# A change to a kernel

A Trainium2 kernel in Tile for eight cores. Each change is traced through the code before it is run; then its result is given, and at the end why.

## The inputs

From the reference program:

~~~python
kernel_name = 'mk_decoder_postln_d1_seqx_r4_e9d6dc'
~~~

The reference program's inputs, by name, type and shape, before any split over the cores:

~~~text
x: bfloat16 [8, 112, 256]
ctx_1024: bfloat16 [8, 375, 256]
L0_attn_qkv_w: bfloat16 [768, 256]
L0_attn_qkv_b: bfloat16 [768]
L0_attn_proj_w: bfloat16 [256, 256]
L0_attn_proj_b: bfloat16 [256]
L0_xattn_ln_gamma: bfloat16 [256]
L0_xattn_ln_beta: bfloat16 [256]
L0_xattn_w_q: bfloat16 [256, 1024]
L0_xattn_w_kv: bfloat16 [256, 2048]
L0_xattn_w_out: bfloat16 [1024, 256]
L0_xattn_b_out: bfloat16 [256]
L0_xattn_gate: bfloat16 [1]
L0_ffn_gate_w: bfloat16 [256, 8]
L0_ffn_ew1: bfloat16 [8, 256, 512]
L0_ffn_ew2: bfloat16 [8, 256, 512]
L0_ffn_ew3: bfloat16 [8, 512, 256]
L0_ffn_sw1: bfloat16 [256, 512]
L0_ffn_sw2: bfloat16 [256, 512]
L0_ffn_sw3: bfloat16 [512, 256]
~~~

## The kernel

This version passes the check below.

~~~python
import math
import numpy as np
import ml_dtypes
import concourse.bass as bass
import concourse.tile as tile
from concourse import mybir
BF = mybir.dt.bfloat16
F32 = mybir.dt.float32
F32R = mybir.dt.float32r
I32 = mybir.dt.int32
ACT = mybir.ActivationFunctionType
ALU = mybir.AluOpType
AX = mybir.AxisListType
ET = mybir.EngineType
EPS = 1e-5
LNEXP = "natural_log_exp_and_others"
SILU = "silu_and_others"
N = 112
HD = 16
KB = 125
P_CAP = 2.0**120
L_SCALE = 2.0**-64
RL_MAX = 35.0
RL_MIN = -80.0
O_MAX = 2.0**96
R_LIM = 1e30
def input_shard_spec():
    return {"ctx_1024": (("core_a", "core_b", "hbm"), None, None)}
def _consts():
    ident = np.eye(128, dtype=np.float32)
    perm = np.zeros((128, 160), np.float32)
    for t in range(2):
        for h in range(2):
            for d in range(16):
                r = h * 16 + d
                perm[t * 32 + r, t * 64 + r] = 1.0
                if d < 8:
                    perm[t * 32 + r + 8, t * 64 + 32 + r] = -1.0
                else:
                    perm[t * 32 + r - 8, t * 64 + 32 + r] = 1.0
    for i in range(32):
        perm[64 + i, 128 + i] = 1.0
    iota = np.tile(np.arange(8, dtype=np.float32)[None, :], (128, 1))
    inv = 1.0 / 10000.0 ** (np.arange(0, HD, 2, dtype=np.float32) / HD)
    fr = np.arange(N, dtype=np.float32)[:, None] * inv[None, :]
    emb = np.concatenate([fr, fr], axis=-1)
    cos = np.tile(np.cos(emb).T, (8, 1))
    sin = np.tile(np.sin(emb).T, (8, 1))
    m0 = ((np.arange(128) % 32) < 16).astype(np.float32)[:, None]
    cb = np.concatenate([ident, perm, iota], axis=1).astype(ml_dtypes.bfloat16)
    cf = np.concatenate([cos, sin, m0, 1.0 - m0], axis=1).astype(np.float32)
    return cb, cf
def kernel(tc, ins, outs):
    nc = tc.nc
    out = outs[0]
    cb_np, cf_np = _consts()
    cb_d = nc.inline_tensor(cb_np, name="cbf")
    cf_d = nc.inline_tensor(cf_np, name="cff")
    V, A, T, G = nc.vector, nc.scalar, nc.tensor, nc.gpsimd
    from contextlib import ExitStack
    with ExitStack() as es:
        P = es.enter_context(tc.tile_pool(name="main", bufs=1))
        PS = es.enter_context(tc.tile_pool(name="ps", bufs=1, space=bass.MemoryType.PSUM))
        def bank(i, shape, dt=F32):
            return PS.tile(shape, dt, tag=f"b{i}", bufs=1, name=f"bk{i}")
        def sb(shape, dt, nm, **kw):
            return P.tile(shape, dt, name=nm, **kw)
        x, ctx = ins["x"], ins["ctx_1024"]
        es.enter_context(
            tc.manual_schedule(engines={ET.PE, ET.Activation, ET.DVE, ET.Pool, ET.SP})
        )
        wz = sb([128, 512], BF, "wz")
        V.memset(wz[:], 0.0)
        ones = sb([128, 128], BF, "ones")
        V.memset(ones[:], 1.0)
        epsc = sb([128, 2], F32, "epsc")
        V.memset(epsc[:, 0:1], EPS)
        V.memset(epsc[:, 1:2], EPS * EPS / (1.0 + EPS))
        cb = sb([128, 296], BF, "cb")
        cf = sb([128, 226], F32, "cf")
        xs = sb([128, 7, 256], BF, "xs")
        xf = x.rearrange("b n d -> (b n) d").rearrange("(t p) d -> p t d", p=128)
        nc.sync.dma_start(out=xs[:, 0:4, :], in_=xf[:, 0:4, :])
        A.dma_start(out=cb[:], in_=cb_d[:, :])
        pid_s = nc.sync.partition_id()
        wqkv = sb([96, 256], BF, "wqkv")
        bqkv = sb([96, 1], BF, "bqkv")
        wv = ins["L0_attn_qkv_w"].rearrange("(s r) d -> s r d", s=3)
        bv = ins["L0_attn_qkv_b"].rearrange("(s r o) -> s r o", s=3, o=1)
        nc.sync.dma_start(out=wqkv[:], in_=wv[:, bass.ds(pid_s * 32, 32), :])
        A.dma_start(out=xs[:, 4:7, :], in_=xf[:, 4:7, :])
        nc.sync.dma_start(out=bqkv[:], in_=bv[:, bass.ds(pid_s * 32, 32), :])
        A.dma_start(out=cf[:], in_=cf_d[:, :])
        cx = sb([KB, 3, 256], BF, "cx")
        A.dma_start(out=cx[:], in_=ctx[0].rearrange("(p k) d -> p k d", k=3))
        wkv = sb([128, 2, 2048], BF, "wkv")
        wkv_r = ins["L0_xattn_w_kv"].rearrange("(k p) m -> p k m", p=128)
        nc.sync.dma_start(out=wkv[:, :, 0:1024], in_=wkv_r[:, :, 0:1024])
        nc.sync.dma_start(out=wkv[:, :, 1024:2048], in_=wkv_r[:, :, 1024:2048])
        wp = sb([128, 2, 256], BF, "wp")
        G.dma_start(out=wp[:], in_=ins["L0_attn_proj_w"].rearrange("(k p) m -> p k m", p=128))
        pb = sb([N, 256], BF, "pb")
        G.dma_start(out=pb[:], in_=ins["L0_attn_proj_b"].rearrange("(o d) -> o d", o=1).to_broadcast([N, 256]))
        gb = sb([128, 2, 2], BF, "gb")
        G.dma_start(out=gb[:, 0, :], in_=ins["L0_xattn_ln_gamma"].rearrange("(k p) -> p k", p=128))
        G.dma_start(out=gb[:, 1, :], in_=ins["L0_xattn_ln_beta"].rearrange("(k p) -> p k", p=128))
        xc = sb([N, 256], BF, "xc")
        nc.sync.dma_start(out=xc[:], in_=x[bass.ds(pid_s, 1), :, :].rearrange("o n d -> (o n) d"))
        wq = sb([128, 2, 1024], BF, "wq")
        nc.sync.dma_start(out=wq[:], in_=ins["L0_xattn_w_q"].rearrange("(k p) m -> p k m", p=128))
        wo = sb([128, 8, 256], BF, "wo")
        wo_r = ins["L0_xattn_w_out"].rearrange("(q t r d) m -> t r d q m", t=2, r=2, d=64)
        for t in range(2):
            for r in range(2):
                nc.sync.dma_start(out=wo[t * 64 : (t + 1) * 64].rearrange("d (q r) m -> r d q m", r=2)[r], in_=wo_r[t, r])
        w1 = sb([128, 9, 2, 512], BF, "w1")
        w2 = sb([128, 9, 2, 512], BF, "w2")
        w3 = sb([128, 9, 4, 256], BF, "w3")
        nc.sync.dma_start(out=w1[:, 8], in_=ins["L0_ffn_sw1"].rearrange("(k p) m -> p k m", p=128))
        nc.sync.dma_start(out=w2[:, 8], in_=ins["L0_ffn_sw2"].rearrange("(k p) m -> p k m", p=128))
        nc.sync.dma_start(out=w3[:, 8], in_=ins["L0_ffn_sw3"].rearrange("(k p) m -> p k m", p=128))
        for e0 in range(0, 8, 2):
            for (w, nm) in ((w1, "L0_ffn_ew1"), (w2, "L0_ffn_ew2"), (w3, "L0_ffn_ew3")):
                nc.sync.dma_start(
                    out=w[:, e0 : e0 + 2],
                    in_=ins[nm][e0 : e0 + 2].rearrange("e (k p) m -> p e k m", p=128),
                )
        ident = cb[:, 0:128]
        perm = cb[0:96, 128:288]
        cosT = cf[:, 0:112]
        sinT = cf[:, 112:224]
        A.preload_act_table_set(LNEXP)
        vx = sb([KB, 3, 16, 65], BF, "vx")
        wpp = sb([128, 2, 16, 32], BF, "wpp")
        vv = sb([N, 8, 2, 32], BF, "vv")
        for q in range(2):
            G.tensor_copy(wpp[:, :, :, q * 16 : q * 16 + 16], wp[:].rearrange("p k (j d) -> p k j d", d=16))
        gt = sb([N, 1], BF, "gt")
        G.dma_start(out=gt[:], in_=ins["L0_xattn_gate"].rearrange("(o d) -> o d", o=1).to_broadcast([N, 1]))
        bo = sb([N, 256], BF, "bo")
        G.dma_start(out=bo[:], in_=ins["L0_xattn_b_out"].rearrange("(o d) -> o d", o=1).to_broadcast([N, 256]))
        gw = sb([128, 2, 8], BF, "gw")
        G.dma_start(out=gw[:], in_=ins["L0_ffn_gate_w"].rearrange("(k p) m -> p k m", p=128))
        G.memset(vx[:, :, :, 64:65], 1.0)
        xpb = sb([N, 256], F32, "xpb")
        G.tensor_tensor(xpb[:], xc[:], pb[:], op=ALU.add)
        gwr = sb([128, 2, 8], F32R, "gwr")
        G.tensor_copy(gwr[:], gw[:])
        identf = sb([N, N], F32, "identf")
        G.tensor_copy(identf[:], ident[0:N, 0:N])
        iota8 = sb([N, 8], F32, "iota8")
        G.tensor_copy(iota8[:], cb[0:N, 288:296])
        gbf = sb([128, 2, 2], F32, "gbf")
        G.tensor_scalar(gbf[:, 0, :], gb[:, 0, :], (1.0 + EPS) ** -0.5, None, op0=ALU.mult)
        G.tensor_copy(gbf[:, 1, :], gb[:, 1, :])
        bad = sb([128, 2], BF, "bad")
        G.memset(bad[:], 0.0)
        dps = bank(5, [128, 512])
        def fill(n, c=512, p=None):
            d = dps if p is None else p
            for _ in range(n):
                T.matmul(d[:, d.shape[1] - c :], lhsT=wz[:, 0 : d.shape[0]], rhs=wz[:, 0:c], start=True, stop=True)
        fill(6)
        xT = sb([128, 2, 896], BF, "xT")
        for u in range(4):
            nt = 2 if u < 3 else 1
            pt = bank(u, [128, 2, 2, 128], BF)
            for j in range(nt):
                for k in range(2):
                    T.transpose(pt[:, k, j, :], xs[:, 2 * u + j, k * 128 : (k + 1) * 128], ident)
            o = xT[:, :, u * 256 : u * 256 + nt * 128].rearrange("p k (j t) -> p k j t", j=nt)
            if u % 2 == 0:
                V.tensor_copy(o, pt[:, :, 0:nt, :])
            else:
                A.copy(o, pt[:, :, 0:nt, :])
        wT = sb([128, 2, 160], BF, "wT")
        pw = bank(4, [128, 2, 160])
        for k in range(2):
            T.matmul(pw[:, k, :], lhsT=wqkv[:, k * 128 : (k + 1) * 128], rhs=perm, start=True, stop=True)
        A.copy(wT[:], pw[:])
        bq = sb([128, 4], F32, "bq")
        pbq = bank(5, [128, 4])
        for g in range(4):
            for t in range(4):
                T.matmul(pbq[g * 32 : (g + 1) * 32, t : t + 1], lhsT=perm[:, t * 32 : (t + 1) * 32], rhs=bqkv[:], start=True, stop=True)
        A.copy(bq[:], pbq[:])
        wpT = sb([128, 4, 256], F32R, "wpT")
        pw4 = bank(6, [128, 4, 256], BF)
        for a in range(4):
            for k in range(2):
                T.transpose(pw4[:, a, k * 128 : (k + 1) * 128], wpp[:, k, 4 * a : 4 * a + 4, :].rearrange("p j d -> p (j d)"), ident)
        V.tensor_scalar(wpT[:, 0:2], pw4[:, 0:2], L_SCALE, None, op0=ALU.mult)
        def qk_proj(bk, col):
            p = bank(bk, [128, 224])
            for k in range(2):
                for g in range(4):
                    T.matmul(
                        p[g * 32 : (g + 1) * 32, :],
                        lhsT=wT[:, k, col : col + 32],
                        rhs=xT[:, k, g * 224 : (g + 1) * 224],
                        start=(k == 0),
                        stop=(k == 1),
                    )
            return p
        def b2(ap):
            return ap.rearrange("p (b n) -> p b n", b=2)
        def rope(pa, pb_, t, r):
            ta = sb([128, 224], F32, f"ta{t}")
            V.scalar_tensor_tensor(b2(ta[:]), b2(pa[:]), bq[:, 2 * t : 2 * t + 1], cosT[:, None, :].to_broadcast([128, 2, 112]), op0=ALU.add, op1=ALU.mult)
            tb = sb([128, 224], F32, f"tb{t}")
            V.scalar_tensor_tensor(b2(tb[:]), b2(pb_[:]), bq[:, 2 * t + 1 : 2 * t + 2], sinT[:, None, :].to_broadcast([128, 2, 112]), op0=ALU.add, op1=ALU.mult)
            V.tensor_tensor(r[:], ta[:], tb[:], op=ALU.add)
        qa_ = qk_proj(7, 0)
        qb_ = qk_proj(0, 32)
        q0 = sb([128, 224], F32, "q0")
        rope(qa_, qb_, 0, q0)
        ka_ = qk_proj(1, 64)
        kb_ = qk_proj(2, 96)
        cT = sb([128, 2, 3, KB], BF, "cT")
        pc = bank(5, [128, 2, 3, 128], BF)
        for b in range(3):
            for k in range(2):
                T.transpose(pc[:, k, b, 0:KB], cx[:, b, k * 128 : (k + 1) * 128], ident[0:KB, 0:KB])
        A.copy(cT[:], pc[:, :, :, 0:KB])
        A.activation(wpT[:, 2:4], pw4[:, 2:4], ACT.Copy, scale=L_SCALE)
        kr = sb([128, 224], F32R, "kr")
        rope(ka_, kb_, 1, kr)
        qm = sb([128, 2, 224], F32R, "qm")
        A.activation(qm[:, 1, :], q0[:], ACT.Copy, scale=cf[:, 225:226])
        V.tensor_scalar(qm[:, 0, :], q0[:], cf[:, 224:225], None, op0=ALU.mult)
        pv = bank(3, [N, 8, 32])
        T.matmul(pv[:], lhsT=bqkv[:].to_broadcast([96, N]), rhs=perm[:, None, 128:160].to_broadcast([96, 8, 32]), start=True, stop=False)
        for b in range(8):
            for k in range(2):
                T.matmul(pv[:, b, :], lhsT=xT[:, k, b * N : (b + 1) * N], rhs=wT[:, k, 128:160], start=False, stop=(k == 1 and b == 7))
        pvr = pv[:].rearrange("p b (h d) -> p b h d", h=2)
        A.copy(vv[:, :, :, 0:16], pvr)
        V.tensor_tensor(vv[:, :, :, 16:32], pvr, vv[:, :, :, 0:16], op=ALU.subtract)
        kT = sb([128, 8, 375], BF, "kT")
        ring2 = [0]
        def nxt():
            ring2[0] += 1
            return 4 + ring2[0] % 2
        def kprep(m, eng):
            pk = bank(nxt(), [128, 375])
            for k in range(2):
                T.matmul(pk[:], lhsT=wkv[:, k, m * 128 : (m + 1) * 128], rhs=cT[:, k].rearrange("p b t -> p (b t)"), start=(k == 0), stop=(k == 1))
            if eng is A:
                A.copy(kT[:, m, :], pk[:])
            else:
                eng.tensor_copy(kT[:, m, :], pk[:])
        def vprep(b, hf, eng):
            pvx = bank(nxt(), [KB, 512])
            for k in range(2):
                T.matmul(pvx[:], lhsT=cT[:, k, b, :], rhs=wkv[:, k, 1024 + hf * 512 : 1536 + hf * 512], start=(k == 0), stop=(k == 1))
            o = vx[:, b, hf * 8 : hf * 8 + 8, 0:64]
            i_ = pvx[:].rearrange("p (h d) -> p h d", h=8)
            if eng is A:
                A.copy(o, i_)
            else:
                eng.tensor_copy(o, i_)
        eg = sb([N, 1], F32, "eg")
        tg = sb([N, 1], F32, "tg")
        def gate_prep():
            A.activation(eg[:], gt[:], ACT.Exp, scale=2.0)
            eg1 = sb([N, 1], F32, "eg1")
            V.tensor_scalar(eg1[:], eg[:], 1.0, None, op0=ALU.add)
            eg2 = sb([N, 1], F32, "eg2")
            V.reciprocal(eg2[:], eg1[:])
            V.tensor_scalar(tg[:], eg2[:], -2.0, 1.0, op0=ALU.mult, op1=ALU.add)
        flag, tiles = {}, {}
        def chain(safe):
            sfx = "s" if safe else ""
            def t_(shape, dt, nm, **kw):
                if nm not in tiles or kw:
                    tiles[nm] = sb(shape, dt, nm + sfx, **kw)
                return tiles[nm]
            def diag(nm, p):
                dg = t_([N, 4, N], BF, p)
                V.tensor_tensor(dg[:], ident[0:N, None, 0:N].to_broadcast([N, 4, N]), nm[:, :, None].to_broadcast([N, 4, N]), op=ALU.mult)
                return dg
            def stats(r, nm):
                st = t_([N, 6], F32, f"st{nm}")
                V.bn_stats(st[:], r[:])
                ag = t_([N, 2], F32, f"ag{nm}")
                V.bn_aggr(ag[:], st[:])
                return ag
            def rstd_of(ag, eps, nm):
                rs = t_([N, 1], F32, f"rs{nm}")
                ln = t_([N, 1], F32, f"ln{nm}")
                A.activation(ln[:], ag[:, 1:2], ACT.Ln, bias=epsc[0:N, 0:1] if eps == EPS else epsc[0:N, 1:2])
                A.activation(rs[:], ln[:], ACT.Exp, scale=-0.5)
                return rs
            if safe:
                A.preload_act_table_set(LNEXP)
            pT = t_([N, 2, 8, 112], BF, "pT")
            sbank = [7, 0, 6, 1]
            def smatmul(st, g, start):
                for b in range(2):
                    T.matmul(st[:, :, b, :], lhsT=kr[g * 32 : (g + 1) * 32, b * N : (b + 1) * N], rhs=qm[g * 32 : (g + 1) * 32, :, b * N : (b + 1) * N], start=start, stop=(start or b == 1))
            po = None
            rl = t_([128, 2, 224], F32, "rl")
            rc = t_([128, 2, 224], F32, "rc")
            oT = t_([128, 4, 112], F32R, "oT")
            def pvhalf(f):
                for c in range(4):
                    rhs = pT[:, :, 4 * f : 4 * f + 4, :].rearrange("p h b (i a c) -> p c a h (b i)", a=4, c=4)
                    for a in range(4):
                        T.matmul(sm[c * 32 : (c + 1) * 32, a, :, 4 * f : 4 * f + 4, :].rearrange("p h b i -> p h (b i)"), lhsT=ones[0:N, 0:32], rhs=rhs[:, c, a], start=True, stop=True)
                for b in range(4 * f, 4 * f + 4):
                    for h in range(2):
                        pg = pT[:, h, b, :].rearrange("p (i a c) -> p c a i", a=4, c=4)
                        for c in range(4):
                            T.matmul(po[c * 32 : (c + 1) * 32, :, h, b, :], lhsT=vv[:, b, h, :], rhs=pg[:, c], start=True, stop=True)
            def lnhalf(f):
                smv = sm[:, :, :, 4 * f : 4 * f + 4, :].rearrange("p a h b i -> p a h (b i)")
                rlv = rl[:, f].rearrange("p (a h r) -> p a h r", a=4, h=2)
                A.activation(rlv, smv, ACT.Ln, scale=L_SCALE)
                A.activation(rc[:, f], rl[:, f], ACT.Exp, scale=-1.0)
            def ohalf(f):
                oTv = oT[:].rearrange("p a (h b i) -> p a h b i", h=2, b=8)[:, :, :, 4 * f : 4 * f + 4, :].rearrange("p a h b i -> p a h (b i)")
                pov = po[:, :, :, 4 * f : 4 * f + 4, :].rearrange("p a h b i -> p a h (b i)")
                V.tensor_tensor(oTv, pov, rc[:, f].rearrange("p (a h r) -> p a h r", a=4, h=2), op=ALU.mult)
            def expo(g, st):
                pg = pT[:, :, 2 * g : 2 * g + 2, :]
                A.activation(pg, st[:], ACT.Exp, scale=0.25)
                if not safe:
                    V.tensor_scalar(pg, pg, P_CAP, None, op0=ALU.min)
            if safe:
                for g in range(4):
                    s = bank(4 + g % 2, [N, 2, 2, 112])
                    for h in range(2):
                        for b in range(2):
                            T.matmul(s[:, h, b, :], lhsT=qm[g * 32 : (g + 1) * 32, h, b * N : (b + 1) * N], rhs=kr[g * 32 : (g + 1) * 32, b * N : (b + 1) * N], start=True, stop=True)
                    nm = t_([N, 4], BF, f"nma{g}")
                    V.tensor_reduce(nm[:], s[:].rearrange("p h b k -> p (h b) k"), axis=AX.X, op=ALU.max, negate=True)
                    dg = diag(nm, f"dga{g}")
                    st = bank(sbank[g], [N, 2, 2, 112])
                    T.matmul(st[:].rearrange("p h b n -> p (h b n)"), lhsT=ones[0:N, 0:N], rhs=dg[:].rearrange("p j n -> p (j n)"), start=True, stop=False)
                    smatmul(st, g, False)
                    expo(g, st)
                po = bank(2, [128, 4, 2, 8, 7])
                sm = bank(3, [128, 4, 2, 8, 7])
                for f in range(2):
                    pvhalf(f)
                    lnhalf(f)
                    ohalf(f)
            else:
                sts = [bank(sbank[g], [N, 2, 2, 112]) for g in range(4)]
                for b in range(2):
                    for g in range(4):
                        T.matmul(sts[g][:, :, b, :], lhsT=kr[g * 32 : (g + 1) * 32, b * N : (b + 1) * N], rhs=qm[g * 32 : (g + 1) * 32, :, b * N : (b + 1) * N], start=True, stop=True)
                kprep(1, A)
                po = bank(2, [128, 4, 2, 8, 7])
                sm = bank(3, [128, 4, 2, 8, 7])
                expo(0, sts[0])
                expo(1, sts[1])
                kprep(2, V)
                pvhalf(0)
                expo(2, sts[2])
                expo(3, sts[3])
                kprep(3, V)
                lnhalf(0)
                pvhalf(1)
                lnhalf(1)
                ohalf(0)
                ohalf(1)
                kprep(4, A)
                kprep(5, A)
            pp = bank(7, [N, 256])
            for a in range(4):
                T.matmul(pp[:], lhsT=oT[:, a, :], rhs=wpT[:, a, :], start=(a == 0), stop=(a == 3))
            if not safe:
                kprep(6, V)
                vprep(0, 0, A)
                vprep(1, 0, A)
            r1 = t_([N, 256], F32, "r1")
            V.tensor_tensor(r1[:], pp[:], xpb[:], op=ALU.add)
            ag1 = stats(r1, "1")
            rsn = rstd_of(ag1, EPS * EPS / (1.0 + EPS), "n")
            if not safe:
                vprep(2, 0, A)
            xn = t_([N, 256], BF, "xn")
            V.tensor_scalar(xn[:], r1[:], ag1[:, 0:1], rsn[:], op0=ALU.subtract, op1=ALU.mult)
            pxn = bank(6, [128, 2, 128], BF)
            xnT = t_([128, 2, N], BF, "xnT")
            for k in range(2):
                T.transpose(pxn[:, k, 0:N], xn[:, k * 128 : (k + 1) * 128], ident[0:N, 0:N])
                V.tensor_scalar(xnT[:, k, :], pxn[:, k, 0:N], gbf[:, 0, k : k + 1], gbf[:, 1, k : k + 1], op0=ALU.mult, op1=ALU.add)
            qT = t_([128, 8, N], BF, "qT")
            for hf in range(2):
                pq = bank(7 - 4 * hf, [128, 4, N])
                for m in range(4):
                    for k in range(2):
                        T.matmul(pq[:, m, :], lhsT=wq[:, k, (hf * 4 + m) * 128 : (hf * 4 + m + 1) * 128], rhs=xnT[:, k, :], start=(k == 0), stop=(k == 1))
                if hf == 0:
                    A.copy(qT[:, 0:4, :], pq[:])
                else:
                    V.tensor_copy(qT[:, 4:8, :], pq[:])
            rs1 = rstd_of(ag1, EPS, "1")
            if not safe:
                gate_prep()
                kprep(7, V)
                vprep(0, 1, V)
                vprep(1, 1, V)
                vprep(2, 1, V)
            x1 = t_([N, 256], F32, "x1")
            V.tensor_scalar(x1[:], r1[:], ag1[:, 0:1], rs1[:], op0=ALU.subtract, op1=ALU.mult)
            xb1 = t_([N, 256], F32, "xb1")
            V.scalar_tensor_tensor(xb1[:], bo[:], tg[:], x1[:], op0=ALU.mult, op1=ALU.add)
            pout = bank(6, [N, 256])
            rv = t_([N, 16, 1], F32, "rv")
            px = t_([KB, 4, 3, 4, N], BF, "px")
            ring = [0]
            sring = [0, 1, 2, 3]
            dgs = {}
            def smax(G_):
                hf, par = G_ // 2, G_ % 2
                r0 = par * 64
                nm = t_([N, 4], BF, f"nmx{G_}")
                for j in range(4):
                    s = bank(j, [N, 375])
                    T.matmul(s[:], lhsT=qT[r0 : r0 + 64, 4 * hf + j, :], rhs=kT[r0 : r0 + 64, 4 * hf + j, :], start=True, stop=True)
                    V.tensor_reduce(nm[:, j : j + 1], s[:], axis=AX.X, op=ALU.max, negate=True)
                dgs[G_] = diag(nm, f"dgx{G_}")
            def xst(hf, b):
                sts = []
                for par in range(2):
                    st = bank(ring[0] % 4, [KB, 4, N])
                    ring[0] += 1
                    sts.append(st)
                    if safe:
                        T.matmul(st[:], lhsT=ones[0:N, 0:KB], rhs=dgs[2 * hf + par][:], start=True, stop=False)
                for j in range(4):
                    for par in range(2):
                        r0 = par * 64
                        T.matmul(
                            sts[par][:, j, :],
                            lhsT=kT[r0 : r0 + 64, 4 * hf + j, b * KB : (b + 1) * KB],
                            rhs=qT[r0 : r0 + 64, 4 * hf + j, :],
                            start=not safe,
                            stop=(not safe or j == 3),
                        )
                for par in range(2):
                    A.activation(px[:, 2 * hf + par, b], sts[par][:], ACT.Exp, scale=0.125)
            pvos = {}
            def xpv(G_, blks):
                hf, par = G_ // 2, G_ % 2
                if G_ not in pvos:
                    pvos[G_] = bank(4 + G_ % 2, [N, 4, 65])
                pvo = pvos[G_]
                for b in blks:
                    for j in range(4):
                        T.matmul(pvo[:, j, :], lhsT=px[:, G_, b, j, :], rhs=vx[:, b, hf * 8 + 2 * j + par, :], start=(b == 0 and j == 0), stop=(b == 2 and j == 3))
                if 2 not in blks:
                    return
                V.reciprocal(rv[:, 4 * G_ : 4 * G_ + 4, :], pvo[:, :, 64:65])
                ob = t_([N, 4, 64], BF, f"ob{G_}")
                V.tensor_tensor(ob[:], pvo[:, :, 0:64], rv[:, 4 * G_ : 4 * G_ + 4, :].to_broadcast([N, 4, 64]), op=ALU.mult)
                return ob
            def xwo(G_, ob):
                hf, par = G_ // 2, G_ % 2
                pot = bank(7, [128, 2, 128], BF)
                for k in range(2):
                    T.transpose(pot[:, k, 0:N], ob[:, 2 * k : 2 * k + 2, :].rearrange("p j d -> p (j d)"), ident[0:N, 0:N])
                ot = t_([128, 2, N], BF, f"ot{G_}")
                V.tensor_copy(ot[:], pot[:, :, 0:N])
                for k in range(2):
                    T.matmul(pout[:], lhsT=ot[:, k, :], rhs=wo[:, (2 * hf + k) * 2 + par, :], start=(G_ == 0 and k == 0), stop=(G_ == 3 and k == 1))
            if safe:
                for G_ in range(4):
                    smax(G_)
            xst(0, 0)
            xst(0, 1)
            xst(0, 2)
            xpv(0, (0, 1))
            xpv(1, (0, 1))
            xst(1, 0)
            ob0 = xpv(0, (2,))
            ob1 = xpv(1, (2,))
            xst(1, 1)
            xwo(0, ob0)
            xst(1, 2)
            xwo(1, ob1)
            xpv(2, (0, 1))
            xpv(3, (0, 1))
            ob2 = xpv(2, (2,))
            ob3 = xpv(3, (2,))
            xwo(2, ob2)
            xwo(3, ob3)
            r2 = t_([N, 256], F32, "r2")
            V.scalar_tensor_tensor(r2[:], pout[:], tg[:], xb1[:], op0=ALU.mult, op1=ALU.add)
            ag2 = stats(r2, "2")
            rs2 = rstd_of(ag2, EPS, "2")
            A.preload_act_table_set(SILU)
            x2 = t_([N, 256], F32, "x2")
            V.tensor_scalar(x2[:], r2[:], ag2[:, 0:1], rs2[:], op0=ALU.subtract, op1=ALU.mult)
            px2 = bank(7, [128, 2, N])
            x2T = t_([128, 2, N], BF, "x2T")
            x2R = t_([128, 2, N], F32R, "x2R")
            for k in range(2):
                T.transpose(px2[:, k, :], x2[:, k * 128 : (k + 1) * 128], identf[:])
            V.tensor_copy(x2T[:], px2[:])
            A.copy(x2R[:], px2[:])
            we = t_([N, 8], F32, "we")
            def gate_mm():
                plg = bank(7, [N, 8])
                for k in range(2):
                    T.matmul(plg[:], lhsT=x2R[:, k, :], rhs=gwr[:, k, :], start=(k == 0), stop=(k == 1))
                return plg
            def gating(plg):
                lg = t_([N, 8], F32, "lg")
                V.tensor_copy(lg[:], plg[:])
                m8 = t_([N, 8], F32, "m8")
                V.max(m8[:], lg[:])
                i8 = t_([N, 8], mybir.dt.uint32, "i8")
                V.max_index(i8[:], m8[:], lg[:])
                i8f = t_([N, 8], F32, "i8f")
                V.tensor_copy(i8f[:], i8[:])
                dd = t_([N, 1], F32, "dd")
                V.tensor_tensor(dd[:], m8[:, 0:1], m8[:, 1:2], op=ALU.subtract)
                th = t_([N, 1], F32, "th")
                A.activation(th[:], dd[:], ACT.Tanh, scale=0.5)
                p12 = t_([N, 2], F32, "p12")
                V.tensor_scalar(p12[:, 0:1], th[:], 0.5, 0.5, op0=ALU.mult, op1=ALU.add)
                V.tensor_scalar(p12[:, 1:2], th[:], -0.5, 0.5, op0=ALU.mult, op1=ALU.add)
                wa = t_([N, 8], F32, "wa")
                V.tensor_scalar(wa[:], iota8[:], i8f[:, 0:1], p12[:, 0:1], op0=ALU.is_equal, op1=ALU.mult)
                wb = t_([N, 8], F32, "wb")
                V.tensor_scalar(wb[:], iota8[:], i8f[:, 1:2], p12[:, 1:2], op0=ALU.is_equal, op1=ALU.mult)
                V.tensor_tensor(we[:], wa[:], wb[:], op=ALU.add)
            order = [8] + list(range(8))
            if safe:
                tiles.pop("sg")
                tiles.pop("hh")
                tiles.pop("accn")
            hhs = {}
            acc = [x2]
            def up(i):
                e = order[i]
                h1 = bank(i % 3, [128, 4, N])
                h2 = bank(3 + i % 3, [128, 4, N])
                for (h_, w_) in ((h1, w1), (h2, w2)):
                    for m in range(4):
                        for k in range(2):
                            T.matmul(h_[:, m, :], lhsT=w_[:, e, k, m * 128 : (m + 1) * 128], rhs=x2T[:, k, :], start=(k == 0), stop=(k == 1))
                sg = t_([128, 4, N], BF, "sg", bufs=3)
                A.activation(sg[:], h1[:], ACT.Silu)
                hh = t_([128, 4, N], BF, "hh", bufs=3)
                V.tensor_tensor(hh[:], h2[:], sg[:], op=ALU.mult)
                hhs[i] = hh
            def down(i):
                e = order[i]
                pe = bank(6 + i % 2, [N, 256])
                for k in range(4):
                    T.matmul(pe[:], lhsT=hhs[i][:, k, :], rhs=w3[:, e, k, :], start=(k == 0), stop=(k == 3))
                na = t_([N, 256], F32, "accn", bufs=2)
                if e == 8:
                    V.tensor_tensor(na[:], pe[:], acc[0][:], op=ALU.add)
                else:
                    V.scalar_tensor_tensor(na[:], pe[:], we[:, e : e + 1], acc[0][:], op0=ALU.mult, op1=ALU.add)
                acc[0] = na
            up(0)
            plg = gate_mm()
            gating(plg)
            up(1)
            down(0)
            if not safe:
                mx = sb([128, 4], F32, "mx")
                mg = sb([128, 3], F32, "mg")
                rlf = rl[:].rearrange("p f n -> p (f n)")
                V.tensor_reduce(mx[:, 0:1], rlf, axis=AX.X, op=ALU.max)
                V.tensor_reduce(mx[:, 1:2], rlf, axis=AX.X, op=ALU.min)
                V.tensor_reduce(mx[:, 2:3], oT[:].rearrange("p a n -> p (a n)").bitcast(F32), axis=AX.X, op=ALU.max, apply_absolute_value=True)
                V.tensor_scalar(mg[:, 0:1], mx[:, 0:1], RL_MAX, None, op0=ALU.is_le)
                V.tensor_scalar(mg[:, 1:2], mx[:, 1:2], RL_MIN, mg[:, 0:1], op0=ALU.is_ge, op1=ALU.mult)
                V.tensor_scalar(mg[:, 2:3], mx[:, 2:3], O_MAX, mg[:, 1:2], op0=ALU.is_le, op1=ALU.mult)
                V.tensor_scalar(bad[:, 0:1], mg[:, 2:3], 0.0, None, op0=ALU.is_equal)
            for i in range(2, 9):
                up(i)
                down(i - 1)
                if not safe and i == 3:
                    rvf = rv[:].rearrange("p h o -> p (h o)")
                    mh = sb([N, 4], F32, "mh")
                    V.tensor_reduce(mh[:, 0:1], rvf, axis=AX.X, op=ALU.max)
                    V.tensor_reduce(mh[:, 1:2], rvf, axis=AX.X, op=ALU.min)
                    V.tensor_scalar(mh[:, 2:3], mh[:, 0:1], R_LIM, None, op0=ALU.is_le)
                    V.tensor_scalar(mh[:, 3:4], mh[:, 1:2], 1.0 / R_LIM, mh[:, 2:3], op0=ALU.is_ge, op1=ALU.mult)
                    V.tensor_scalar(bad[0:N, 1:2], mh[:, 3:4], 0.0, None, op0=ALU.is_equal)
                if not safe and i == 4:
                    pfl = bank(7, [1, 2])
                    T.matmul(pfl[:], lhsT=ones[:, 0:1], rhs=bad[:], start=True, stop=True)
                    fs = sb([1, 1], F32, "fs")
                    V.tensor_reduce(fs[:], pfl[:], axis=AX.X, op=ALU.add)
                    fi = sb([1, 1], I32, "fi")
                    V.tensor_copy(fi[:], fs[:])
                    flag["fi"] = fi
            A.preload_act_table_set(LNEXP)
            down(8)
            if not safe:
                flag["r"] = nc.values_load(
                    flag["fi"][:],
                    engines=[ET.PE, ET.Activation, ET.DVE],
                    min_val=0,
                    max_val=384,
                    skip_runtime_bounds_check_because="a count of rows, only compared with zero",
                )
            ag3 = stats(acc[0], "3")
            rs3 = rstd_of(ag3, EPS, "3")
            V.tensor_scalar(y[:], acc[0][:], ag3[:, 0:1], rs3[:], op0=ALU.subtract, op1=ALU.mult)
        kprep(0, A)
        y = sb([N, 256], BF, "y")
        chain(False)
        with tc.If(flag["r"] > 0, preferred_fallthrough_block=False):
            chain(True)
        every = sb([N, 8, 256], BF, "every")
        with tc.collective(replica_groups=[list(range(8))], shared_outs=[every[:]], sems=1) as cc:
            (recv,) = cc.sems
            cc.remote_dma_broadcast_einops(every[:], y[:], remote_sem=recv, repeat="R p f -> S p R f")
            cc.wait_inc(recv, 16, acquire=[every[:]])
        nc.sync.dma_start(out=out.rearrange("b n d -> n b d"), in_=every[:])
~~~

## The check

Each version is built for the chip and then run in the instruction-level simulator with its race detector on. The run must end, and the outputs must be finite and agree with the reference within bounds. A version can fail by a data race, a semaphore race, a deadlock, NaN or inf, wrong values, a read of memory that it has not written, or a refusal by the build. The simulator fills memory that was never written with NaN and refuses most reads of bytes that still belong to an earlier tile. Tile gives a tile its slot at its first write; tiles of one tag take their slots in the order in which the code first writes them, while other ready work may be reordered; a deadlock over slots is found when the kernel is built. The race detector takes semaphore waits and drains, with what follows from them, as order. Queue order serves between TensorE's matmuls and transposes, except in the row-tile case below; on another engine it does not order a compute instruction's write after an earlier compute instruction's read, whatever the distance. It also counts as data races, when nothing orders them, two engines on one PSUM bank and 32-partition quadrant, reads included; two matmuls from different row tiles of one tiling mode into one bank and quadrant; and two Pool instructions in which different Q7 cores both read or both write the same 16 partitions, the cores being counted from each operand's start partition. A wait on an engine's compute instruction covers its earlier compute instructions. Most reads of SBUF or PSUM bytes last written under another tensor's name are refused, padding included.

## Change 1, to the kernel above

~~~diff
--- before.py
+++ after.py
@@ -178,18 +178,11 @@
         for k in range(2):
             T.matmul(pw[:, k, :], lhsT=wqkv[:, k * 128 : (k + 1) * 128], rhs=perm, start=True, stop=True)
         A.copy(wT[:], pw[:])
-        bq = sb([128, 4], F32, "bq")
-        pbq = bank(5, [128, 4])
-        for g in range(4):
-            for t in range(4):
-                T.matmul(pbq[g * 32 : (g + 1) * 32, t : t + 1], lhsT=perm[:, t * 32 : (t + 1) * 32], rhs=bqkv[:], start=True, stop=True)
-        A.copy(bq[:], pbq[:])
         wpT = sb([128, 4, 256], F32R, "wpT")
         pw4 = bank(6, [128, 4, 256], BF)
         for a in range(4):
             for k in range(2):
                 T.transpose(pw4[:, a, k * 128 : (k + 1) * 128], wpp[:, k, 4 * a : 4 * a + 4, :].rearrange("p j d -> p (j d)"), ident)
-        V.tensor_scalar(wpT[:, 0:2], pw4[:, 0:2], L_SCALE, None, op0=ALU.mult)
         def qk_proj(bk, col):
             p = bank(bk, [128, 224])
             for k in range(2):
@@ -212,6 +205,12 @@
             V.tensor_tensor(r[:], ta[:], tb[:], op=ALU.add)
         qa_ = qk_proj(7, 0)
         qb_ = qk_proj(0, 32)
+        bq = sb([128, 4], F32, "bq")
+        pbq = bank(5, [128, 4])
+        for g in range(4):
+            for t in range(4):
+                T.matmul(pbq[g * 32 : (g + 1) * 32, t : t + 1], lhsT=perm[:, t * 32 : (t + 1) * 32], rhs=bqkv[:], start=True, stop=True)
+        A.copy(bq[:], pbq[:])
         q0 = sb([128, 224], F32, "q0")
         rope(qa_, qb_, 0, q0)
         ka_ = qk_proj(1, 64)
@@ -222,12 +221,11 @@
             for k in range(2):
                 T.transpose(pc[:, k, b, 0:KB], cx[:, b, k * 128 : (k + 1) * 128], ident[0:KB, 0:KB])
         A.copy(cT[:], pc[:, :, :, 0:KB])
-        A.activation(wpT[:, 2:4], pw4[:, 2:4], ACT.Copy, scale=L_SCALE)
         kr = sb([128, 224], F32R, "kr")
         rope(ka_, kb_, 1, kr)
         qm = sb([128, 2, 224], F32R, "qm")
-        A.activation(qm[:, 1, :], q0[:], ACT.Copy, scale=cf[:, 225:226])
-        V.tensor_scalar(qm[:, 0, :], q0[:], cf[:, 224:225], None, op0=ALU.mult)
+        for h in range(2):
+            A.activation(qm[:, h, :], q0[:], ACT.Copy, scale=cf[:, 224 + h : 225 + h])
         pv = bank(3, [N, 8, 32])
         T.matmul(pv[:], lhsT=bqkv[:].to_broadcast([96, N]), rhs=perm[:, None, 128:160].to_broadcast([96, 8, 32]), start=True, stop=False)
         for b in range(8):
@@ -236,6 +234,8 @@
         pvr = pv[:].rearrange("p b (h d) -> p b h d", h=2)
         A.copy(vv[:, :, :, 0:16], pvr)
         V.tensor_tensor(vv[:, :, :, 16:32], pvr, vv[:, :, :, 0:16], op=ALU.subtract)
+        for t in range(2):
+            V.tensor_scalar(wpT[:, 2 * t : 2 * t + 2], pw4[:, 2 * t : 2 * t + 2], L_SCALE, None, op0=ALU.mult)
         kT = sb([128, 8, 375], BF, "kT")
         ring2 = [0]
         def nxt():
@@ -249,6 +249,9 @@
                 A.copy(kT[:, m, :], pk[:])
             else:
                 eng.tensor_copy(kT[:, m, :], pk[:])
+        def rfill(n):
+            d = bank(nxt(), [128, 512])
+            fill(n, 512, d)
         def vprep(b, hf, eng):
             pvx = bank(nxt(), [KB, 512])
             for k in range(2):
@@ -294,7 +297,7 @@
             if safe:
                 A.preload_act_table_set(LNEXP)
             pT = t_([N, 2, 8, 112], BF, "pT")
-            sbank = [7, 0, 6, 1]
+            sbank = [7, 0, 1, 6]
             def smatmul(st, g, start):
                 for b in range(2):
                     T.matmul(st[:, :, b, :], lhsT=kr[g * 32 : (g + 1) * 32, b * N : (b + 1) * N], rhs=qm[g * 32 : (g + 1) * 32, :, b * N : (b + 1) * N], start=start, stop=(start or b == 1))
@@ -350,44 +353,50 @@
                 for b in range(2):
                     for g in range(4):
                         T.matmul(sts[g][:, :, b, :], lhsT=kr[g * 32 : (g + 1) * 32, b * N : (b + 1) * N], rhs=qm[g * 32 : (g + 1) * 32, :, b * N : (b + 1) * N], start=True, stop=True)
-                kprep(1, A)
                 po = bank(2, [128, 4, 2, 8, 7])
                 sm = bank(3, [128, 4, 2, 8, 7])
                 expo(0, sts[0])
                 expo(1, sts[1])
-                kprep(2, V)
+                rfill(2)
+                kprep(1, V)
                 pvhalf(0)
+                rfill(1)
                 expo(2, sts[2])
                 expo(3, sts[3])
-                kprep(3, V)
                 lnhalf(0)
                 pvhalf(1)
+                kprep(2, V)
                 lnhalf(1)
+                rfill(2)
                 ohalf(0)
                 ohalf(1)
-                kprep(4, A)
-                kprep(5, A)
+                kprep(3, A)
             pp = bank(7, [N, 256])
             for a in range(4):
                 T.matmul(pp[:], lhsT=oT[:, a, :], rhs=wpT[:, a, :], start=(a == 0), stop=(a == 3))
             if not safe:
-                kprep(6, V)
-                vprep(0, 0, A)
-                vprep(1, 0, A)
+                kprep(4, A)
+                kprep(5, A)
             r1 = t_([N, 256], F32, "r1")
             V.tensor_tensor(r1[:], pp[:], xpb[:], op=ALU.add)
             ag1 = stats(r1, "1")
+            if not safe:
+                kprep(6, V)
             rsn = rstd_of(ag1, EPS * EPS / (1.0 + EPS), "n")
             if not safe:
-                vprep(2, 0, A)
+                vprep(0, 0, A)
+                vprep(1, 0, A)
             xn = t_([N, 256], BF, "xn")
             V.tensor_scalar(xn[:], r1[:], ag1[:, 0:1], rsn[:], op0=ALU.subtract, op1=ALU.mult)
-            pxn = bank(6, [128, 2, 128], BF)
             xnT = t_([128, 2, N], BF, "xnT")
             for k in range(2):
-                T.transpose(pxn[:, k, 0:N], xn[:, k * 128 : (k + 1) * 128], ident[0:N, 0:N])
-                V.tensor_scalar(xnT[:, k, :], pxn[:, k, 0:N], gbf[:, 0, k : k + 1], gbf[:, 1, k : k + 1], op0=ALU.mult, op1=ALU.add)
+                pxn = bank(6 - 6 * k, [128, 128], BF)
+                T.transpose(pxn[:, 0:N], xn[:, k * 128 : (k + 1) * 128], ident[0:N, 0:N])
+                V.tensor_scalar(xnT[:, k, :], pxn[:, 0:N], gbf[:, 0, k : k + 1], gbf[:, 1, k : k + 1], op0=ALU.mult, op1=ALU.add)
             qT = t_([128, 8, N], BF, "qT")
+            if not safe:
+                vprep(2, 0, A)
+                kprep(7, V)
             for hf in range(2):
                 pq = bank(7 - 4 * hf, [128, 4, N])
                 for m in range(4):
@@ -400,10 +409,6 @@
             rs1 = rstd_of(ag1, EPS, "1")
             if not safe:
                 gate_prep()
-                kprep(7, V)
-                vprep(0, 1, V)
-                vprep(1, 1, V)
-                vprep(2, 1, V)
             x1 = t_([N, 256], F32, "x1")
             V.tensor_scalar(x1[:], r1[:], ag1[:, 0:1], rs1[:], op0=ALU.subtract, op1=ALU.mult)
             xb1 = t_([N, 256], F32, "xb1")
@@ -470,22 +475,36 @@
             if safe:
                 for G_ in range(4):
                     smax(G_)
+            def xfill(n):
+                if not safe:
+                    d = bank(7, [128, 512])
+                    fill(n, 512, d)
             xst(0, 0)
             xst(0, 1)
+            if not safe:
+                vprep(0, 1, V)
+                vprep(1, 1, V)
             xst(0, 2)
+            if not safe:
+                vprep(2, 1, V)
             xpv(0, (0, 1))
             xpv(1, (0, 1))
             xst(1, 0)
+            xfill(1)
             ob0 = xpv(0, (2,))
             ob1 = xpv(1, (2,))
             xst(1, 1)
+            xfill(2)
             xwo(0, ob0)
             xst(1, 2)
+            xfill(1)
             xwo(1, ob1)
+            xfill(1)
             xpv(2, (0, 1))
             xpv(3, (0, 1))
             ob2 = xpv(2, (2,))
             ob3 = xpv(3, (2,))
+            xfill(1)
             xwo(2, ob2)
             xwo(3, ob3)
             r2 = t_([N, 256], F32, "r2")
@@ -493,17 +512,26 @@
             ag2 = stats(r2, "2")
             rs2 = rstd_of(ag2, EPS, "2")
             A.preload_act_table_set(SILU)
+            if not safe:
+                d = bank(0, [128, 512])
+                fill(11, 512, d)
+            x2b = t_([N, 256], BF, "x2b")
+            V.tensor_scalar(x2b[:], r2[:], ag2[:, 0:1], rs2[:], op0=ALU.subtract, op1=ALU.mult)
+            px2 = bank(7, [128, 2, 128], BF)
+            x2T = t_([128, 2, N], BF, "x2T")
+            for k in range(2):
+                T.transpose(px2[:, k, 0:N], x2b[:, k * 128 : (k + 1) * 128], ident[0:N, 0:N])
+            V.tensor_copy(x2T[:], px2[:, :, 0:N])
             x2 = t_([N, 256], F32, "x2")
             V.tensor_scalar(x2[:], r2[:], ag2[:, 0:1], rs2[:], op0=ALU.subtract, op1=ALU.mult)
-            px2 = bank(7, [128, 2, N])
-            x2T = t_([128, 2, N], BF, "x2T")
             x2R = t_([128, 2, N], F32R, "x2R")
-            for k in range(2):
-                T.transpose(px2[:, k, :], x2[:, k * 128 : (k + 1) * 128], identf[:])
-            V.tensor_copy(x2T[:], px2[:])
-            A.copy(x2R[:], px2[:])
             we = t_([N, 8], F32, "we")
             def gate_mm():
+                px2f = bank(6, [128, 2, N])
+                for k in range(2):
+                    T.transpose(px2f[:, k, :], x2[:, k * 128 : (k + 1) * 128], identf[:])
+                A.copy(x2R[:], px2f[:])
+                up(1)
                 plg = bank(7, [N, 8])
                 for k in range(2):
                     T.matmul(plg[:], lhsT=x2R[:, k, :], rhs=gwr[:, k, :], start=(k == 0), stop=(k == 1))
@@ -563,7 +591,6 @@
             up(0)
             plg = gate_mm()
             gating(plg)
-            up(1)
             down(0)
             if not safe:
                 mx = sb([128, 4], F32, "mx")
~~~

### Trace

1. The hunks in order.
- `bq`/`pbq` (bank 5) move from before `pw4` to after `qk_proj(0, 32)`.
- Both halves of `wpT` become VectorE `tensor_scalar` ops, placed after `vv`; `pw4` (bank 6) stays live longer.
- Both halves of `qm` become ScalarE `activation` ops.
- A new helper `rfill` takes a tile on bank 4 or 5 from `nxt()` that nothing reads.
- `sbank` becomes `[7, 0, 1, 6]`.
- `kprep` and `vprep` calls move and change engines; `rfill` calls are added.
- `pxn` becomes one tile per k, on banks 6 and 0.
- The three hf=1 `vprep` calls move between the `xst` calls; `xfill` uses bank 7 and a `fill(11)` uses bank 0.
- `x2T` is made from a new bf16 tile `x2b` through a bf16 `px2` (bank 7); the fp32 transposes move into `gate_mm` on bank 6, which also calls `up(1)`.
- The separate `up(1)` is deleted.

2. `bq`. `rope` reads `bq` as a closure, and its first call, `rope(qa_, qb_, 0, q0)`, follows the new `A.copy(bq[:], pbq[:])`. Could bank 5 be held? Its earlier tile is `dps`, last written by `fill(6)`. Its next tile is `pc`, whose first transpose comes after the bq copy in the code. The two projections before `pbq` need only `wT`, `xT` and banks 7 and 0, so PE does not wait on VectorE there. No cycle appears.

3. `wpT` and `pw4`. The loop gives slices 0:2 and 2:4, together all four, both before `pp` reads `wpT`. VectorE may read bf16 from PSUM, and the output is in SBUF. The next tile on bank 6 is `sts[3]`, inside `chain(False)`, after those reads. Nothing between them uses tag b6: `pv` is bank 3 and `kprep(0, A)` is bank 5.

4. `qm`. With h=0 the scale is `cf[:, 224:225]`, with h=1 `cf[:, 225:226]`, the same masks as before. ScalarE takes a [P,1] scale as a pointer operand. All of `qm` is written before any `smatmul` or the fast score loop.

5. The ring on banks 4 and 5, counted by hand. `kprep(0)` raises `ring2[0]` to 1, hence bank 5. Then:
- `rfill` 4, `kprep(1)` 5, `rfill` 4, `kprep(2)` 5, `rfill` 4, `kprep(3)` 5;
- `kprep(4)` 4, `kprep(5)` 5, `kprep(6)` 4;
- `vprep(0,0)` 5, `vprep(1,0)` 4, `vprep(2,0)` 5, `kprep(7)` 4;
- `vprep(0,1)` 5, `vprep(1,1)` 4, `vprep(2,1)` 5; then `pvos[0]` 4 and `pvos[1]` 5.
Each copied tile has its copy emitted right after its matmuls, so every slot's last accessor precedes the next first write in the code. The first `rfill` follows `pw`, read by `A.copy(wT[:], pw[:])`.

6. Can an unread fill tile race with its successor? `fill` writes the whole 128 rows by 512 columns with `wz`, memset to zero at the start. Successors on banks 4 and 5 are `kprep` matmuls with K=128. On bank 7 the successors are the K=112 transposes of `pot`; on bank 0, after the eleven fills, `up(0)` with K=128. None sits on a separate row tile: the 32-row `kr` and 64-row `kT` matmuls never follow an unread fill on the same bank. TensorE order serves, as the Trainium skill's PSUM page says that matmul writes land in issue order. All eleven fills on one bank are TensorE alone.

7. `sbank`. Banks 7, 0, 1, 6 held `qa_`, `qb_`, `ka_` and `pw4`, all read by VectorE earlier. Each 32-row group g still has its own bank, so no two row tiles share one. `expo(2)` frees bank 1 and `expo(3)` frees bank 6 before `pxn` or `xst`. In the safe pass each `st` is consumed by its own `expo`.

8. The attention order. `po` and `sm` are on banks 2 and 3. `lnhalf(0)` reads bank 3 before `pvhalf(1)` in code order, and Tile serializes a same-bank pair of engines within a tile. This order existed before; `kprep(2, V)` and `rfill` are on other banks. `pp` takes bank 7 after `expo(0)`.

9. `pxn`. k=0 uses `6 - 0 = 6`, k=1 uses `6 - 6 = 0`. The [128,128] bf16 shape holds 112 columns, and only `0:N` is read. Bank 0's former tile `sts[1]` was read by `expo(1)`; the next, `xst` ring 0 (or `smax` j=0 in the safe pass), comes after the VectorE read. Bank 6 passes on to `pout`.

10. Are moved `kT` and `vx` parts written before use? Calls for m = 0 to 7 (0; 1, 2, 3; 4, 5; 6; 7) all precede `xst(0, 0)`. `xpv(0)` and `xpv(1)` read heads `2*j + par`, 0 to 7, written by the hf=0 calls. Heads 8 to 15 are first read by `xpv(2, (0, 1))`, after the three hf=1 calls. Column 64 keeps its GpSimd memset. The safe pass skips the preparations and reads what the first pass left.

11. `xfill` and `pout`. Does a fill break an open accumulation? The `pout` group is on bank 6 and the `pvo` groups on 4 and 5; fills are on bank 7. A start flag clears only its own bank. Before the first `xfill`, bank 7 held `pq`, copied by ScalarE; each `pot` is copied to `ot` before the next fill. No clash.

12. The x2 part. `x2b` is the same expression as `x2` with a bf16 output, so `x2T` carries the same rounded values as before. `px2[:, k, 0:N]` is a bf16 transpose of a bf16 tile with the bf16 `ident`, legal and full in every byte read. `x2` is written before `gate_mm` transposes it. `px2f` takes bank 6 after `r2` has read `pout`; `A.copy(x2R...)` frees it before `down(0)` takes bank 6. `plg` takes bank 7 after `x2T` has read `px2`.

13. Does `up(1)` inside `gate_mm` resolve? `up`, `order` and `hhs` are defined in `chain` before the call. It uses banks 1 and 4; bank 4's last tile, `pvos[2]`, was read for `ob2`. `hhs[1]` is ready for `down(1)` at i=2. `sg` and `hh` have three buffers: tile 3 reuses slot 0 at i=3, after `down(0)`. So the deleted `up(1)` is exactly replaced, in both passes.

14. Space. The one new SBUF tile is `x2b`, 512 bytes per partition, created once and reused by the safe pass. No sum is needed.

15. No fault was found. The riskiest new access is the set of fill tiles that nothing reads, closed by `fill` being full-row TensorE work whose successors on the same bank are full-row TensorE writes. Next is the late hf=1 `vprep`, closed by `xpv(2, (0, 1))` being its first reader. The forecast is a pass.

Verdict before the run: it passes the check (chance of passing: 93 in 100).

### Result

The version passed the check.

## Why change 1 passed

A near version read memory that it had not written, or went out of bounds:

~~~text
concourse.bass_interp.WorkerFailure: Worker process crashed during simulation: 1 (exit code 1), 2 (exit code 1), 3 (exit code 1), 4 (exit code 1), 5 (exit code 1), 6 (exit code 1), 7 (exit code 1), 8 (exit code 1)
Worker 1 raised RuntimeError: Attempt to read data for sbuf tensor tg_335 (id: 51) accessed memory that's uninitialized
(The other workers' errors are in this exception's `raised`, and on stderr.)
~~~

From that version to this one:

~~~diff
--- before.py
+++ after.py
@@ -408,4 +408,6 @@
                     V.tensor_copy(qT[:, 4:8, :], pq[:])
             rs1 = rstd_of(ag1, EPS, "1")
+            if not safe:
+                gate_prep()
             x1 = t_([N, 256], F32, "x1")
             V.tensor_scalar(x1[:], r1[:], ag1[:, 0:1], rs1[:], op0=ALU.subtract, op1=ALU.mult)
@@ -481,5 +483,4 @@
             xst(0, 1)
             if not safe:
-                gate_prep()
                 vprep(0, 1, V)
                 vprep(1, 1, V)
~~~

The change regroups preparation work around its readers, and the place that could most easily break is a tile whose only writer is moved past its first reader. `tg` is one: it is written only by the last line of `gate_prep()`, and `V.scalar_tensor_tensor(xb1[:], bo[:], tg[:], x1[:], op0=ALU.mult, op1=ALU.add)` reads it ahead of the cross-attention.

The near version calls `gate_prep()` between `xst(0, 1)` and `vprep(0, 1, V)`, after that read. Its run stopped with "sbuf tensor tg_335 (id: 51) accessed memory that's uninitialized". The message names the tensor but not the reader. `tg` has only two readers, and the other, the `r2` line, follows `gate_prep()` in both versions, so the reader is the `xb1` line.

Here the call stands directly after `rs1 = rstd_of(ag1, EPS, "1")`, before `x1` and `xb1`, so the bytes are written first. The safe pass skips the call and reads what the first pass left. The rule, from the task's check and the message, is that a tile's bytes must be written before the first read.

The same order holds for the writers that the change does move: every `kT` slice precedes `xst(0, 0)`, and the hf=1 `vprep` calls precede `xpv(2, (0, 1))`. The unread fill tiles are followed on their banks by TensorE writes that contract over 96 or more rows, none of them from a 32-row or 64-row tile.

On a chip. No chip run of this version is shown, and a pass in the simulator leaves that open.

The trace in hindsight. The forecast was right, and step 10 came nearest to deciding it: it follows the moved writers of `kT` and `vx` to their first readers. It leaves out `gate_prep()`, whose following calls the diff removes, so `tg` and `xb1` were never checked, and the near version's fault is exactly there.

Step 2 is false where it says "so PE does not wait on VectorE there": the projections read `xT`, two of whose four copies are VectorE's `V.tensor_copy(o, pt[:, :, 0:nt, :])`, and bank 0 was last read by one of them. Its finding of no cycle stands.

Step 6 is loose about successors: every `rfill` lands on bank 4, where the first two are followed by another `rfill` and only the third by a `kprep`, and on bank 7 two of the `xfill` calls are followed by another fill before a `pot`. Its conclusion stands. Step 11's "each `pot` is copied to `ot` before the next fill" holds for the fills that follow a `pot`.

The pass settles the doubts about unread fills and `up(1)` inside `gate_mm` for the simulator.

To carry over. When preparation calls are moved among their readers, list every tile each helper writes, the small ones such as a gate scalar included, and find the first reader of each in code order.
